# A change to a kernel

A Trainium2 kernel in raw Bass. Each change is traced through the code before it is run; then its result is given, and at the end why.

## The inputs

From the reference program:

~~~python
kernel_name = 'mk_seq_preln_d1_jaxref_r4_b929b8'
~~~

The reference program's inputs, by name, type and shape:

~~~text
L0_attn_x: float32 [4, 2048, 256]
L0_attn_W_in: float32 [1024, 256]
L0_attn_conv_w: float32 [512, 1, 4]
L0_attn_conv_b: float32 [512]
L0_attn_W_x: float32 [33, 512]
L0_attn_W_dt: float32 [512, 1]
L0_attn_b_dt: float32 [512]
L0_attn_A_log: float32 [16]
L0_attn_D: float32 [512]
L0_attn_W_out: float32 [256, 512]
L0_ffn_w1_w: float32 [1024, 256]
L0_ffn_w1_s: float32 [1024]
L0_ffn_w2_w: float32 [1024, 256]
L0_ffn_w2_s: float32 [1024]
L0_ffn_h1_w: float32 [1024, 1024]
L0_ffn_h1_s: float32 [1024]
L0_ffn_h2_w: float32 [1024, 1024]
L0_ffn_h2_s: float32 [1024]
L0_ffn_w3_w: float32 [256, 1024]
L0_ffn_w3_s: float32 [256]
~~~

## The kernel

This version passes the check below. Parts that the changes do not touch are left out, as marked.

~~~python
from contextlib import ExitStack
import concourse.bass as bass
from concourse import mybir
F32 = mybir.dt.float32
F32R = mybir.dt.float32r
I32 = mybir.dt.int32
ALU = mybir.AluOpType
ACT = mybir.ActivationFunctionType
P = 128
EPS = 1e-5
LOW = -40.0
HIGH = 40.0
T = 256
NT = T // P
TB = 512
NTB = TB // P
def program(nc, x, w_in, conv_w, conv_b, w_x, w_dt, b_dt, a_log, d_skip, w_out,
            w1, s1, w2, s2, h1, t1, h2, t2, w3, s3, x1_dram, out):
    BATCH, SEQ, DIM = x.shape
    DI = w_out.shape[0]
    TAPS = conv_w.shape[-1]
    NS = a_log.shape[0]
    HID = w1.shape[1]
    KD, ET, KH = DIM // P, DI // P, HID // P
    CHUNKS = BATCH * SEQ // T
    PER_SEQ = SEQ // T
    CB = BATCH * SEQ // TB
    HALO = TAPS - 1
# ... lines 29 to 31 left out
    ROW_B, ROW_C, ROW_DT = 0, 32, 64
# ... lines 33 to 37 left out
    with ExitStack() as ctx:
        def sb(name, shape, dt=F32, where=ctx):
            return where.enter_context(nc.sbuf_tensor(name, shape, dt))
        def sem(name):
            return ctx.enter_context(nc.semaphore(name))
        ident = sb("ident", [P, P])
# ... lines 44 to 51 left out
        a_only = ctx.enter_context(ExitStack())
        w_in_sb = sb("w_in_sb", [P, KD, 2 * DI], where=a_only)
        w_x_sb = sb("w_x_sb", [P, ET, P], where=a_only)
        w_out_sb = sb("w_out_sb", [P, ET, DIM], where=a_only)
        conv_w_sb = sb("conv_w_sb", [P, ET, TAPS], where=a_only)
        conv_b_sb = sb("conv_b_sb", [P, ET], where=a_only)
        w_dt_sb = sb("w_dt_sb", [P, ET], where=a_only)
        b_dt_sb = sb("b_dt_sb", [P, ET], where=a_only)
        d_sb = sb("d_sb", [P, ET], where=a_only)
        neg_a = sb("neg_a", [P, NS], where=a_only)
        conv_diag = sb("conv_diag", [P, ET, TAPS, P], where=a_only)
        d_diag = sb("d_diag", [P, ET, P], where=a_only)
        keep = sb("keep", [P, CHUNKS + 1], where=a_only)
        keep_next = sb("keep_next", [P, 2], where=a_only)
        x_sb = sb("x_sb", [P, 2, NT, DIM], where=a_only)
        bn = sb("bn", [P, NT, 6], where=a_only)
        mv = sb("mv", [P, NT, 2], where=a_only)
        log_var = sb("log_var", [P, NT], where=a_only)
        rstd = sb("rstd", [P, NT], where=a_only)
        xn = sb("xn", [P, NT, DIM], where=a_only)
        xnT = sb("xnT", [P, KD, T], where=a_only)
        xp = sb("xp", [P, ET, HALO + T], where=a_only)
        sig = sb("sig", [P, ET, T], where=a_only)
# ... lines 75 to 92 stand in the diff
        low_found = sb("low_found", [P, 1], I32, where=a_only)
        not_exact = sb("not_exact", [P, 1], where=a_only)
        ones = sb("ones", [P, 1], where=a_only)
        a_only.close()
        xb = sb("xb", [P, 2, NTB, DIM])
# ... lines 98 to 101 left out
        xn_b = sb("xn_b", [P, NTB, DIM])
        silu_b = sb("silu_b", [P, 2, TB])
        prod_b = sb("prod_b", [P, NTB, DIM])
        out_sb = sb("out_sb", [P, 2, NTB, DIM])
# ... lines 106 to 108 left out
        high = {name: sb(f"{name}_high", shape, F32R) for name, shape in row_shapes.items()}
        low = {name: sb(f"{name}_low", shape, F32R) for name, shape in row_shapes.items()}
# ... lines 111 to 120 stand in the diff
        setup = sem("setup")
        a_ready = sem("a_ready")
# ... lines 123 to 125 left out
        stats_ready = sem("stats_ready")
        logvar_done = sem("logvar_done")
# ... lines 128 to 134 stand in the diff
        zmin_ready = sem("zmin_ready")
        soft_step = sem("soft_step")
        dt_ready = sem("dt_ready")
        u_ready = sem("u_ready")
        decay_ready = sem("decay_ready")
        ub_ready = sem("ub_ready")
        scan_done = sem("scan_done")
        carry_ready = sem("carry_ready")
# ... lines 143 to 153 stand in the diff
        def after(eng, s, value):
# ... lines 155 to 213 stand in the diff
            act.wait_ge(step, base + 2)
            nc.scalar.activation(dst, dst, ACT.Exp, scale=-1.0).then_inc(step, 1)
        RING = 6
# ... lines 217 to 219 left out
        J_OUT = J_H2 + KH
# ... lines 221 to 260 left out
        def on_flag(eng, pass_b):
            eng.wait_ge(flag_ready, 1)
            value = eng.value_load(flag[0:1, 0:1])
# ... lines 264 to 283 left out
        def _(sp):
            sp.dma_start(w_in_sb[:], w_in.rearrange("(k p) n -> p k n", p=P)).then_inc(weights_in, 16)
            sp.dma_start(conv_w_sb[:], conv_w.rearrange("(e p) o k -> p e (o k)", p=P)).then_inc(weights_in, 16)
            for dst, src in ((conv_b_sb, conv_b), (w_dt_sb, w_dt), (b_dt_sb, b_dt), (d_sb, d_skip)):
                sp.dma_start(dst[:], src).then_inc(weights_in, 16)
            sp.dma_start(neg_a[:], a_log.rearrange("(o n) -> o n", o=1).to_broadcast([P, NS])).then_inc(weights_in, 16)
            sp.dma_start(w_out_sb[:], w_out.rearrange("(k p) n -> p k n", p=P)).then_inc(weights_in, 16)
            sp.wait_ge(setup, 6)
            w_x_rows = w_x.rearrange("(k p) n -> p k n", p=P)
            sp.dma_start(w_x_sb[:, :, ROW_B:ROW_B + NS], w_x_rows[:, :, 0:NS]).then_inc(weights_in, 16)
            sp.dma_start(w_x_sb[:, :, ROW_C:ROW_C + NS], w_x_rows[:, :, NS:2 * NS]).then_inc(weights_in, 16)
            with nc.allow_non_contiguous_dma(reason="the one column of dt, once"):
                sp.dma_start(w_x_sb[:, :, ROW_DT:ROW_DT + 1], w_x_rows[:, :, 2 * NS:]).then_inc(weights_in, 16)
            def both(first, first_value, second, second_value):
                values = [v if isinstance(v, int) else sp.snap(v) for v in (first_value, second_value)]
                sp.wait_ge(setup, 6)
                after(sp, first, values[0])
                after(sp, second, values[1])
            def load_x(c, par):
                both(xn_ready, c - 1, x_in, 16 * c)
                sp.dma_start(x_sb[:, par:par + 1], x_rows[:, bass.ds(c, 1)]).then_inc(x_in, 16)
            def load_res(c, par):
                both(x1_ready, c - 1, xres_in, 16 * c)
                sp.dma_start(x_res[:, par:par + 1], x_rows[:, bass.ds(c, 1)]).then_inc(xres_in, 16)
            def store_x1(c, par):
                both(x1_ready, c + 1, x1_out, 16 * c)
                sp.dma_start(x1_rows[:, bass.ds(c, 1)], x1_sb[:, par:par + 1]).then_inc(x1_out, 16)
            load_x(0, 0)
            load_x(1, 1)
            load_res(0, 0)
            load_res(1, 1)
            for dst, src in ((full["w1"], w1), (full["w2"], w2), (full["h1"], h1), (full["h2"], h2), (full["w3"], w3)):
                sp.dma_start(dst[:], src.rearrange("(k p) n -> p k n", p=P)).then_inc(mlp_weights_in, 16)
            for k, s in enumerate((s1, s2, t1, t2)):
                sp.dma_start(scales[:, k], s).then_inc(mlp_weights_in, 16)
            sp.dma_start(s3_row[:], s3.rearrange("(o n) -> o n", o=1).to_broadcast([P, DIM])).then_inc(mlp_weights_in, 16)
            load_x(2, 0)
            load_x(3, 1)
# ... lines 322 to 330 stand in the diff
            for c in (CHUNKS - 2, CHUNKS - 1):
                store_x1(c, c % 2)
            sp.wait_ge(x1_out, 16 * CHUNKS)
            sp.wait_ge(carry_ready, NS * CHUNKS)
# ... lines 335 to 337 left out
            def body(c, par, more):
                if more:
                    load_b(c + 1, 1 - par)
                both(out_ready, c + 1, out_stored, 16 * c)
                sp.dma_start(out_rows[:, bass.ds(c, 1)], out_sb[:, par:par + 1]).then_inc(out_stored, 16)
            def pass_b(exact):
                load_b(0, 0)
                bodies_b(sp, body)
# ... lines 346 to 348 left out
        def _(pool):
            nc.gpsimd.memset(w_x_sb[:], 0.0).then_inc(setup, 1)
            nc.gpsimd.memset(ident[:], 1.0).then_inc(setup, 1)
# ... lines 352 to 354 left out
            nc.gpsimd.memset(xp[:], 0.0).then_inc(setup, 1)
            pool.wait_ge(setup, 6)
            nc.gpsimd.affine_select(out=ident[:], in_=ident[:], compare_op=ALU.is_equal, fill=0.0, base=0,
                                    pattern=[[-1, P]], channel_multiplier=1).then_inc(setup, 1)
# ... lines 359 to 365 stand in the diff
                pool.wait_ge(u_ready, c + 1)
                pool.wait_ge(keep_ready, c + 1)
                def carry_out(n):
                    pool.wait_ge(scan_done, NS * c + n + 1)
                    nc.gpsimd.tensor_tensor(carry[:, n, :], h[:, n % 2, :, T - 1],
# ... lines 371 to 377 stand in the diff
                                            ALU.mult).then_inc(ub_ready, 1)
                    if n >= 1:
# ... lines 380 to 386 stand in the diff
                    nc.gpsimd.tensor_copy(rounded["h2"][:], full["h2"][:]).then_inc(rounded_pool, 1)
            on_flag(pool, pass_b)
        @block.scalar
        def _(act):
            nc.scalar.preload_act_table_set("natural_log_exp_and_others")
            act.wait_ge(weights_in, 16 * 11)
            nc.scalar.activation(neg_a[:], neg_a[:], ACT.Exp).then_inc(a_ready, 1)
            act.wait_ge(diag_ready, 1)
            act.wait_ge(setup, 8)
            def after_setup(s, value):
                value = value if isinstance(value, int) else act.snap(value)
                act.wait_ge(setup, 8)
# ... lines 399 to 451 stand in the diff
                nc.scalar.activation(keep_next[:, par:par + 1], keep[:, bass.ds(c + 1, 1)], ACT.Copy).then_inc(keep_ready, 1)
                for n in range(NS):
# ... lines 454 to 464 stand in the diff
                nc.scalar.activation(log_var_b[:], mv_b[:, :, 1], ACT.Ln, bias=eps[:, 0:1]).then_inc(logvar_b_done, 1)
                act.wait_ge(logvar_b_done, c + 1)
                nc.scalar.activation(rstd_b[:], log_var_b[:], ACT.Exp, scale=-0.5).then_inc(rstd_b_ready, 1)
            def take(job, dst, func, scale, done):
                bank, place, of_bank = job
                act.wait_ge(ring_full, place + 1)
                nc.scalar.activation(dst, ring[bank], func, scale=scale).then_inc(ring_taken[bank], 1)
                act.wait_ge(ring_taken[bank], of_bank + 1)
                act.sem_inc(done, 1)
            def take_wide(job, row, slot, func, scale):
                after(act, rows_split, row - WIDE + 1)
                take(job, wide[:, slot], func, scale, wide_ready)
            def turned_rows(c, par, exact):
                for d in range(KD):
                    if exact:
                        take_wide(turn_job(c, d), split_turn(c, d), wide_turn_slot(par, d), ACT.Copy, 1.0)
                    else:
                        take(turn_job(c, d), whole["xnT_b"][:, d], ACT.Copy, 1.0, xnT_b_ready)
            def high_gated(c, par, o):
                row = split_job(c, o)
                act.wait_ge(wide_ready, row + 1)
                nc.scalar.activation(high["act1"][:, o], wide[:, wide_slot(par, o)], ACT.Copy).then_inc(high_ready, 1)
            def pass_b(exact):
                def body(c, par, more):
                    for o in range(KH):
                        if not exact:
                            after(act, gated_ready, KH * c + o - 1)
                        elif o >= 2:
                            act.wait_ge(wide_ready, split_job(c, o - 2) + 1)
                        take(ring_job(c, J_L1 + 2 * o), silu_b[:, o % 2], ACT.Silu, scales[:, 0, o:o + 1], silu_b_ready)
                        if exact and o >= 1:
                            high_gated(c, par, o - 1)
                    if exact:
                        high_gated(c, par, KH - 1)
                    if more:
                        rstd_of(c + 1)
                    for o in range(KH):
                        if exact:
                            take_wide(ring_job(c, J_H1 + o), split_job(c, S_H1 + o), wide_slot(par, S_H1 + o), ACT.Gelu, scales[:, 2, o:o + 1])
                        else:
                            take(ring_job(c, J_H1 + o), whole["act2"][:, o], ACT.Gelu, scales[:, 2, o:o + 1], hidden1_ready)
                    if more:
                        turned_rows(c + 1, 1 - par, exact)
                    for o in range(KH):
                        if exact:
                            slot = wide_slot(par, S_H2 + o - (0 if more else KD))
                            take_wide(ring_job(c, J_H2 + o), split_job(c, S_H2 + o), slot, ACT.Gelu, scales[:, 3, o:o + 1])
                        else:
                            take(ring_job(c, J_H2 + o), whole["act1"][:, o], ACT.Gelu, scales[:, 3, o:o + 1], hidden2_ready)
                if exact:
                    nc.scalar.activation(rounded["w3"][:], full["w3"][:], ACT.Copy).then_inc(rounded_act, 1)
                rstd_of(0)
                turned_rows(0, 0, exact)
                bodies_b(act, body)
            on_flag(act, pass_b)
        @block.vector
        def _(dve):
# ... lines 522 to 524 left out
            nc.vector.tensor_scalar(neg_a[:], neg_a[:], -1.0, None, ALU.mult)
            for e in range(ET):
                for k in range(TAPS):
# ... lines 528 to 535 stand in the diff
                    last.then_inc(bn_done, 1)
                    dve.wait_ge(setup, 8)
                    dve.wait_ge(bn_done, c + 1)
# ... lines 539 to 587 stand in the diff
                    dve.wait_ge(ub_ready, NS * c + n + 1)
                    for q in range(NT):
# ... lines 590 to 602 stand in the diff
                                                       op0=ALU.mult, op1=ALU.add).then_inc(y_added[q], 1)
                recur(0)
                for n in range(NS):
                    if n + 1 < NS:
# ... lines 607 to 609 left out
                    if isinstance(c, int) and c == 0 and n >= 2:
                        look_at_weights(2 * (n - 2))
                        look_at_weights(2 * (n - 2) + 1)
            pieces = [full[name][:].rearrange("p k n -> p (k n)")[:, at:at + PIECE].bitcast(I32)
                      for name, shape in mlp_shapes.items() for at in range(0, shape[1] * shape[2], PIECE)]
            assert len(pieces) + 2 <= 2 * NS - 2 and len(pieces) + 3 == FLAG_STEPS
            def look_at_weights(step):
# ... lines 617 to 627 left out
                elif step == last_or + 1:
                    nc.vector.tensor_scalar(low_bits, low_bits, LOW_MASK, None, ALU.bitwise_and).then_inc(flag_step, 1)
                elif step == last_or + 2:
# ... lines 631 to 637 stand in the diff
            def stats_b(c, par):
# ... lines 639 to 647 left out
            def normalize_b(c, par):
                dve.wait_ge(rstd_b_ready, c + 1)
                for q in range(NTB):
                    last = nc.vector.tensor_scalar(xn_b[:, q], xb[:, par, q], mv_b[:, q, 0:1], rstd_b[:, q:q + 1],
                                                   ALU.subtract, ALU.mult)
                last.then_inc(xn_b_ready, 1)
            def gate(c, par, o, exact):
                bank, place, of_bank = ring_job(c, J_L1 + 2 * o + 1)
                dve.wait_ge(silu_b_ready, KH * c + o + 1)
                dve.wait_ge(ring_full, place + 1)
                if exact:
                    row = split_job(c, o)
                    after(dve, rows_split, row - WIDE + 1)
                    dst = wide[:, wide_slot(par, o)]
                else:
                    dst = whole["act1"][:, o]
                nc.vector.scalar_tensor_tensor(out=dst, in0=ring[bank], scalar=scales[:, 1, o:o + 1], in1=silu_b[:, o % 2],
                                               op0=ALU.mult, op1=ALU.mult).then_inc(ring_taken[bank], 1)
                dve.wait_ge(ring_taken[bank], of_bank + 1)
                dve.sem_inc(wide_ready if exact else gated_ready, 1)
            def take_high(row, slot, dst):
                dve.wait_ge(wide_ready, row + 1)
                nc.vector.tensor_copy(dst, wide[:, slot]).then_inc(high_ready, 1)
            def take_low(row, slot, high_part, dst):
                dve.wait_ge(high_ready, row + 1)
                nc.vector.tensor_tensor(dst, wide[:, slot], high_part.bitcast(F32), ALU.subtract).then_inc(rows_split, 1)
# ... lines 674 to 681 left out
            def pass_b(exact):
                def body(c, par, more):
                    if more:
                        stats_b(c + 1, 1 - par)
                    for o in range(KH):
                        gate(c, par, o, exact)
                        if exact and o >= 1:
                            low_gated(c, par, o - 1)
                    if exact:
                        low_gated(c, par, KH - 1)
                    if more:
                        normalize_b(c + 1, 1 - par)
                    if exact:
                        for o in range(KH):
                            split("act2", o, split_job(c, S_H1 + o), wide_slot(par, S_H1 + o))
                        if more:
                            split_turned(c + 1, 1 - par)
                        for o in range(KH):
                            split("act1", o, split_job(c, S_H2 + o), wide_slot(par, S_H2 + o - (0 if more else KD)))
                    for j in range(NTB // 2):
                        bank, place, of_bank = ring_job(c, J_OUT + j)
                        dve.wait_ge(ring_full, place + 1)
                        nc.vector.tensor_tensor(prod_b[:, 2 * j:2 * j + 2], ring[bank].rearrange("p (n d) -> p n d", n=2),
                                                s3_row[:].rearrange("p (o d) -> p o d", o=1).to_broadcast([P, 2, DIM]),
                                                ALU.mult).then_inc(ring_taken[bank], 1)
                        dve.wait_ge(ring_taken[bank], of_bank + 1)
                    after(dve, out_stored, 16 * (c - 1))
                    nc.vector.tensor_tensor(out_sb[:, par], prod_b[:], xb[:, par], ALU.add).then_inc(out_ready, 1)
# ... lines 710 to 716 left out
                bodies_b(dve, body)
            on_flag(dve, pass_b)
        @block.tensor
        def _(pe):
            pe.wait_ge(weights_in, 16 * 11)
            pe.wait_ge(setup, 8)
# ... lines 723 to 789 stand in the diff
                    for q in range(NT):
                        after(pe, y_added[q], NS * c + n)
                        for e in range(ET):
                            last = nc.tensor.transpose(turned[q][:, e * P:(e + 1) * P], h[:, n % 2, e, q * P:(q + 1) * P], ident[:])
                        last.then_inc(turn_full[q], 1)
                    between(n)
                    if n % 2 == 0:
                        k = n // 2 + 2
                        if k < PAIRS:
                            pair_rows(c, par, k)
                        elif more:
                            pair_rows(c + 1, 1 - par, k - PAIRS)
# ... lines 802 to 808 stand in the diff
            pe.wait_ge(mlp_weights_in, 16 * 10)
            def free(job):
                bank, place, of_bank = job
                after(pe, ring_taken[bank], of_bank)
                return ring[bank]
            def turn_rows(c):
                pe.wait_ge(xn_b_ready, c + 1)
                for d in range(KD):
                    bank = free(turn_job(c, d))
                    for q in range(NTB):
                        last = nc.tensor.transpose(bank[:, q * P:(q + 1) * P], xn_b[:, q, d * P:(d + 1) * P], ident[:])
                    last.then_inc(ring_full, 1)
            def pass_b(exact):
# ... lines 822 to 830 left out
                def layer(c, job0, weights, rows, first_split, rows_ready):
                    first = RING // 2
# ... lines 833 to 845 left out
                def body(c, par, more):
                    if exact:
                        pe.wait_ge(rows_split, split_turn(c, KD - 1) + 1)
                    else:
                        pe.wait_ge(xnT_b_ready, KD * (c + 1))
                    parts = parts_of("xnT_b")
                    for o in range(KH):
                        for j, weights in enumerate((weights_of("w1"), weights_of("w2"))):
                            bank = free(ring_job(c, J_L1 + 2 * o + j))
                            for d in range(KD):
                                for i, part in enumerate(parts):
                                    last = nc.tensor.matmul(bank, weights[:, d, o * P:(o + 1) * P], part[:, d],
                                                            start=(d + i == 0), stop=(d == KD - 1 and i == len(parts) - 1))
                            last.then_inc(ring_full, 1)
                    layer(c, J_H1, weights_of("h1"), "act1", 0, gated_ready)
                    if more:
                        turn_rows(c + 1)
                    if exact and isinstance(c, int) and c == 0:
                        pe.wait_ge(rounded_pool, 1)
                        pe.wait_ge(rounded_act, 1)
                    layer(c, J_H2, weights_of("h2"), "act2", S_H1, hidden1_ready)
                    banks_of = [free(ring_job(c, J_OUT + j)) for j in range(NTB // 2)]
                    parts = parts_of("act1")
                    w3_of = weights_of("w3")
                    for half in range(2):
                        for k in range(KH):
                            if half == 0:
                                wait_row(c, k, S_H2, hidden2_ready)
                            for j, bank in enumerate(banks_of):
                                q = 2 * j + half
                                for i, part in enumerate(parts):
                                    last = nc.tensor.matmul(bank[:, half * DIM:(half + 1) * DIM], part[:, k, q * P:(q + 1) * P], w3_of[:, k],
                                                            start=(k + i == 0), stop=(k == KH - 1 and i == len(parts) - 1))
                                if half == 1 and k == KH - 1:
                                    last.then_inc(ring_full, 1)
# ... lines 881 to 911 left out
~~~

## The check

Each version is built for the chip and then run in the instruction-level simulator with its race detector on. The run must end, and the outputs must be finite and agree with the reference within bounds. A version can fail by a data race, a semaphore race, a deadlock, NaN or inf, wrong values, a read of memory that it has not written, or a refusal by the build. The simulator fills memory that was never written with NaN and refuses most reads of bytes that still belong to an earlier tile. The race detector takes semaphore waits and drains, with what follows from them, as order. Queue order serves between TensorE's matmuls and transposes, except in the row-tile case below; on another engine it does not order a compute instruction's write after an earlier compute instruction's read, whatever the distance. It also counts as data races, when nothing orders them, two engines on one PSUM bank and 32-partition quadrant, reads included; two matmuls from different row tiles of one tiling mode into one bank and quadrant; and two Pool instructions in which different Q7 cores both read or both write the same 16 partitions, the cores being counted from each operand's start partition. A wait on an engine's compute instruction covers its earlier compute instructions. Most reads of SBUF or PSUM bytes last written under another tensor's name are refused, padding included.

## Change 1, to the kernel above

~~~diff
--- before.py
+++ after.py
@@ -75,18 +75,19 @@
         xc = sb("xc", [P, ET, T], where=a_only)
         ssm = sb("ssm", [P, 2, T], where=a_only)
         c_tok = sb("c_tok", [P, 2, NT, NS], where=a_only)
-        z = sb("z", [P, ET, T], where=a_only)
-        soft = sb("soft", [P, ET, T], where=a_only)
         dt = sb("dt", [P, 2, ET, T], where=a_only)
         u = sb("u", [P, 2, ET, T], where=a_only)
         b_row = sb("b_row", [P, 2, 2, T], where=a_only)
         ub = sb("ub", [P, 2, ET, T], where=a_only)
+        decay = sb("decay", [P, 2, ET, T], where=a_only)
         h = sb("h", [P, 2, ET, T], where=a_only)
         carry = sb("carry", [P, NS, ET], where=a_only)
         acc = sb("acc", [P, 2, NT, DI], where=a_only)
         gsig = sb("gsig", [P, NT, DI], where=a_only)
         g = sb("g", [P, NT, DI], where=a_only)
         gT = gsig[:].rearrange("p n d -> p (n d)").rearrange("p (e t) -> p e t", t=T)
+        z = g[:].rearrange("p n d -> p (n d)").rearrange("p (e t) -> p e t", t=T)
+        soft = sig
         low_bits = gsig[:].rearrange("p n d -> p (n d)").bitcast(I32)
         x_res = sb("x_res", [P, 2, NT, DIM], where=a_only)
         x1_sb = sb("x1_sb", [P, 2, NT, DIM], where=a_only)
@@ -111,10 +112,10 @@
         WIDE = 4
         wide = sb("wide", [P, WIDE, TB])
         banks = ctx.enter_context(nc.psum_tensor("banks", [P, 8, 512], F32))
-        decay = [banks[:, 2 * s:2 * s + 2, :].rearrange("p b t -> p (b t)").rearrange("p (e t) -> p e t", t=T) for s in range(2)]
-        turned = [banks[:, 4 + n, :] for n in range(NT)]
-        front_bank = banks[:, 6, :]
-        post_bank = banks[:, 7, :]
+        turned = [banks[:, n, :] for n in range(NT)]
+        front_banks = [banks[:, 2 + n, :] for n in range(2)]
+        post_banks = [banks[:, 4 + n, :] for n in range(3)]
+        pair_bank = banks[:, 7, :]
         ring = [banks[:, n, :] for n in range(6)]
         weights_in = sem("weights_in")
         mlp_weights_in = sem("mlp_weights_in")
@@ -128,7 +129,7 @@
         rstd_ready = sem("rstd_ready")
         xn_ready = sem("xn_ready")
         front_full = sem("front_full")
-        front_taken = sem("front_taken")
+        front_taken = {eng: sem(f"front_taken_{eng}") for eng in ("act", "dve")}
         halo_ready = sem("halo_ready")
         silu_step = sem("silu_step")
         xc_ready = sem("xc_ready")
@@ -143,11 +144,14 @@
         keep_ready = sem("keep_ready")
         turn_full = [sem(f"turn_full{n}") for n in range(NT)]
         y_added = [sem(f"y_added{n}") for n in range(NT)]
+        pair_full = sem("pair_full")
+        pair_taken = sem("pair_taken")
         gm_ready = sem("gm_ready")
         gate_step = sem("gate_step")
         g_ready = sem("g_ready")
-        post_full = sem("post_full")
-        post_taken = sem("post_taken")
+        g_turned = sem("g_turned")
+        gT_ready = sem("gT_ready")
+        y_out_full = sem("y_out_full")
         xres_in = sem("xres_in")
         x1_ready = sem("x1_ready")
         x1_out = sem("x1_out")
@@ -155,59 +159,49 @@
             if not (isinstance(value, int) and value <= 0):
                 eng.wait_ge(s, value)
         FJ = 10
-        F_XN, F_XP, F_CONV, F_SSM, F_C, F_DT, F_ACC = 0, 1, 3, 5, 6, 7, 8
-        PE_FRONT = {2: 0, 3: 1, 4: 2, 5: 3, 6: 4, 9: 5, 10: 6, 11: 7, 12: 8, 14: 9}
-        PE_POST = {5: 0, 7: 1, 9: 2}
-        PJ = 3
+        F_XN, F_XP, F_CONV, F_SSM, F_DT, F_C, F_ACC = 0, 1, 3, 5, 6, 7, 8
+        TAKER = {k: "dve" if k in (F_CONV, F_CONV + 1, F_DT) else "act" for k in range(FJ)}
+        PE_FRONT = {0: [F_XP], 1: [F_XP + 1], 2: [F_CONV], 3: [F_CONV + 1], 7: [F_SSM], 8: [F_DT], 9: [F_C], 10: [F_ACC], 11: [F_ACC + 1]}
+        PE_LN = 13
         PAIRS = NS // 2
+        def front_bank(k):
+            return front_banks[k % 2]
         def front_job(c, k):
             return FJ * c + k
-        def post_bank_order(post, more):
-            order = []
-            for n in range(NS):
-                if post and n in PE_POST:
-                    order.append(("p", PE_POST[n]))
-                if n % 2 == 0 and (more or n // 2 + 2 < PAIRS):
-                    order.append(("b", n // 2 + 2))
-            return {job: at for at, job in enumerate(order)}
-        LONG, SHORT = PAIRS + PJ, PAIRS
-        def post_bank_base(c):
-            return 2 if isinstance(c, int) and c == 0 else 2 + SHORT + LONG * (c - 1)
-        def post_bank_job(c, job):
-            first, last = (isinstance(c, int) and c == n for n in (0, CHUNKS - 1))
-            return post_bank_base(c) + post_bank_order(not first, not last)[job]
-        def pair_job(c, k):
-            if k >= 2:
-                return post_bank_job(c, ("b", k))
-            if isinstance(c, int) and c == 0:
-                return k
-            return post_bank_job(c - 1, ("b", PAIRS + k))
-        def post_job(c, j):
-            if isinstance(c, int) and c == CHUNKS - 1:
-                return post_bank_base(c) + LONG - 2 + j
-            return post_bank_job(c + 1, ("p", j))
-        def bodies(front, scan, post, start, eng):
-            def body(c, par, has_front, has_post):
+        def wait_taken(eng, c, k):
+            c, k = c + k // FJ, k % FJ
+            taker = TAKER[k]
+            before = sum(TAKER[i] == taker for i in range(k))
+            each = sum(t == taker for t in TAKER.values())
+            after(eng, front_taken[taker], each * c + before + 1 if not (isinstance(c, int) and c < 0) else 0)
+        def bodies(norm, front, scan, post, start, eng):
+            def body(c, par, has_norm, has_front, has_post):
                 def between(n):
                     if has_post:
                         post(c - 1, 1 - par, n)
                     if has_front:
                         front(c + 1, 1 - par, n)
+                    if has_norm:
+                        norm(c + 2, par, n)
                 scan(c, par, between, has_front)
+            for n in range(NS):
+                norm(0, 0, n)
             for n in range(NS):
                 front(0, 0, n)
             start()
-            body(0, 0, True, False)
-            body(1, 1, True, True)
+            for n in range(NS):
+                norm(1, 1, n)
+            body(0, 0, True, True, False)
+            body(1, 1, True, True, True)
             with eng.Fori(1, CHUNKS // 2 - 1) as pair:
-                body(2 * pair, 0, True, True)
-                body(2 * pair + 1, 1, True, True)
-            body(CHUNKS - 2, 0, True, True)
-            body(CHUNKS - 1, 1, False, True)
+                body(2 * pair, 0, True, True, True)
+                body(2 * pair + 1, 1, True, True, True)
+            body(CHUNKS - 2, 0, False, True, True)
+            body(CHUNKS - 1, 1, False, False, True)
             for n in range(NS):
                 post(CHUNKS - 1, 1, n)
         def sigmoid(dst, src, ready, value, step, base, act):
-            act.wait_ge(ready, value)
+            after(act, ready, value)
             nc.scalar.activation(dst, src, ACT.Exp, scale=-1.0).then_inc(step, 1)
             act.wait_ge(step, base + 1)
             nc.scalar.activation(dst, dst, ACT.Ln, bias=1.0).then_inc(step, 1)
@@ -322,9 +316,9 @@
             with sp.Fori(1, CHUNKS // 2 - 1) as pair:
                 for k in range(2):
                     c = 2 * pair + k
+                    load_x(c + 2, k)
                     store_x1(c - 2, k)
                     load_res(c, k)
-                    load_x(c + 2, k)
             for c in (CHUNKS - 2, CHUNKS - 1):
                 store_x1(c - 2, c % 2)
                 load_res(c, c % 2)
@@ -359,7 +353,7 @@
             nc.gpsimd.memset(keep[:, 0:CHUNKS:PER_SEQ], 0.0).then_inc(setup, 1)
             pool.wait_ge(setup, 8)
             def front(c, par, n):
-                if n == NS - 1:
+                if n == 13:
                     pool.wait_ge(dt_ready, c + 1)
                     nc.gpsimd.tensor_tensor(u[:, par], dt[:, par], xc[:], ALU.mult).then_inc(u_ready, 1)
             def scan(c, par, between, more):
@@ -371,7 +365,7 @@
                                             keep_next[:, par:par + 1].to_broadcast([P, ET]), ALU.mult).then_inc(carry_ready, 1)
                 for n in range(NS):
                     if n % 2 == 0:
-                        pool.wait_ge(post_taken, pair_job(c, n // 2) + 1)
+                        pool.wait_ge(pair_taken, PAIRS * c + n // 2 + 1)
                     after(pool, scan_done, NS * c + n - 1)
                     nc.gpsimd.tensor_tensor(ub[:, n % 2], u[:, par],
                                             b_row[:, (n // 2) % 2, n % 2:n % 2 + 1, :].to_broadcast([P, ET, T]),
@@ -380,7 +374,7 @@
                         carry_out(n - 1)
                     between(n)
                 carry_out(NS - 1)
-            bodies(front, scan, lambda c, par, n: None, lambda: None, pool)
+            bodies(lambda c, par, n: None, front, scan, lambda c, par, n: None, lambda: None, pool)
             pool.wait_ge(mlp_weights_in, 16 * 10)
             def pass_b(exact):
                 if exact:
@@ -399,53 +393,55 @@
                 after(act, s, value)
             def take_front(c, k, dst, src):
                 act.wait_ge(front_full, front_job(c, k) + 1)
-                nc.scalar.activation(dst, src, ACT.Copy).then_inc(front_taken, 1)
+                nc.scalar.activation(dst, src, ACT.Copy).then_inc(front_taken["act"], 1)
             def take_acc(c, par, q):
                 after(act, gm_ready, c - 1)
-                take_front(c, F_ACC + q, acc[:, par, q], front_bank)
+                take_front(c, F_ACC + q, acc[:, par, q], front_bank(F_ACC + q))
             def take_pair(c, k):
-                act.wait_ge(post_full, pair_job(c, k) + 1)
+                act.wait_ge(pair_full, PAIRS * c + k + 1)
                 after(act, ub_ready, NS * c + 2 * k - 2)
-                nc.scalar.activation(b_row[:, k % 2], post_bank.rearrange("p (n t) -> p n t", n=2), ACT.Copy).then_inc(post_taken, 1)
-            def front(c, par, n):
-                if n == 2:
+                nc.scalar.activation(b_row[:, k % 2], pair_bank.rearrange("p (n t) -> p n t", n=2), ACT.Copy).then_inc(pair_taken, 1)
+            def norm(c, par, n):
+                if n == 12:
                     act.wait_ge(stats_ready, c + 1)
                     nc.scalar.activation(log_var[:], mv[:, :, 1], ACT.Ln, bias=eps[:, 0:1]).then_inc(logvar_done, 1)
                     act.wait_ge(logvar_done, c + 1)
                     nc.scalar.activation(rstd[:], log_var[:], ACT.Exp, scale=-0.5).then_inc(rstd_ready, 1)
-                if n == 4:
-                    take_front(c, F_XN, xnT[:].rearrange("p k t -> p (k t)"), front_bank)
-                if n == 5:
+            def front(c, par, n):
+                if n == 0:
+                    take_front(c, F_XN, xnT[:].rearrange("p k t -> p (k t)"), front_bank(F_XN))
+                if n == 3:
                     act.wait_ge(front_full, front_job(c, F_XP) + 1)
                     goes_on = keep[:, 0:1] if isinstance(c, int) and c == 0 else keep_next[:, 1 - par:2 - par]
                     after(act, keep_ready, c)
                     nc.scalar.activation(xp[:, :, 0:HALO], xp[:, :, T:T + HALO], ACT.Copy,
                                          scale=goes_on).then_inc(halo_ready, 1)
                     act.wait_ge(halo_ready, c + 1)
-                if n in (5, 7):
-                    j = (n - 5) // 2
-                    take_front(c, F_XP + j, xp[:, 2 * j:2 * j + 2, HALO:], front_bank.rearrange("p (e t) -> p e t", e=2))
-                if n == 9:
-                    sigmoid(sig[:], xc[:], front_taken, front_job(c, F_CONV) + 2, silu_step, 3 * c, act)
+                if n in (3, 4):
+                    j = n - 3
+                    take_front(c, F_XP + j, xp[:, 2 * j:2 * j + 2, HALO:], front_bank(F_XP + j).rearrange("p (e t) -> p e t", e=2))
+                if n == 7:
+                    sigmoid(sig[:], xc[:], front_taken["dve"], 3 * c + 2, silu_step, 3 * c, act)
+                if n == 10:
+                    take_front(c, F_SSM, ssm[:, par], front_bank(F_SSM)[:, 0:T])
                 if n == 11:
-                    take_front(c, F_SSM, ssm[:, par], front_bank[:, 0:T])
-                if n == 12:
-                    take_front(c, F_C, c_tok[:, par], front_bank[:, 0:NT * P].rearrange("p (n r) -> p n r", n=NT)[:, :, ROW_C:ROW_C + NS])
-                if n == 14:
                     act.wait_ge(zmin_ready, c + 1)
                     nc.scalar.activation(soft[:], soft[:], ACT.Exp).then_inc(soft_step, 1)
                     act.wait_ge(soft_step, 2 * c + 1)
                     nc.scalar.activation(soft[:], soft[:], ACT.Ln, bias=1.0).then_inc(soft_step, 1)
+                if n == 13:
+                    take_front(c, F_C, c_tok[:, par], front_bank(F_C)[:, 0:NT * P].rearrange("p (n r) -> p n r", n=NT)[:, :, ROW_C:ROW_C + NS])
+                if n in (14, 15):
+                    take_acc(c, par, n - 14)
                 if n == 15:
-                    take_acc(c, par, 0)
                     take_pair(c, 0)
             def post(c, par, n):
-                if n == 3:
+                if n == 5:
                     sigmoid(gsig[:], g[:], gm_ready, c + 1, gate_step, 3 * c, act)
-                if n in (7, 9):
-                    j = (n - 7) // 2
-                    act.wait_ge(post_full, post_job(c, j) + 1)
-                    nc.scalar.activation(gT[:, 2 * j:2 * j + 2], post_bank.rearrange("p (e t) -> p e t", e=2), ACT.Copy).then_inc(post_taken, 1)
+                if n in (8, 9):
+                    j = n - 8
+                    act.wait_ge(g_turned, 2 * c + j + 1)
+                    nc.scalar.activation(gT[:, 2 * j:2 * j + 2], post_banks[j].rearrange("p (e t) -> p e t", e=2), ACT.Copy).then_inc(gT_ready, 1)
             def scan(c, par, between, more):
                 act.wait_ge(dt_ready, c + 1)
                 after_setup(carry_ready, NS * (c - 1))
@@ -454,11 +450,9 @@
                     if n % 2 == 1:
                         take_pair(c, (n + 1) // 2) if n < NS - 1 else None
                     after(act, scan_done, NS * c + n - 1)
-                    nc.scalar.activation(decay[n % 2], dt[:, par], ACT.Exp, scale=neg_a[:, n:n + 1]).then_inc(decay_ready, 1)
-                    if n == 1:
-                        take_acc(c, par, 1)
+                    nc.scalar.activation(decay[:, n % 2], dt[:, par], ACT.Exp, scale=neg_a[:, n:n + 1]).then_inc(decay_ready, 1)
                     between(n)
-            bodies(front, scan, post, lambda: None, act)
+            bodies(norm, front, scan, post, lambda: None, act)
             act.wait_ge(mlp_weights_in, 16 * 10)
             def rstd_of(c):
                 act.wait_ge(stats_b_ready, c + 1)
@@ -528,8 +522,8 @@
                     nc.vector.tensor_scalar(conv_diag[:, e, k], ident[:], conv_w_sb[:, e, k:k + 1], None, ALU.mult)
                 last = nc.vector.tensor_scalar(d_diag[:, e], ident[:], d_sb[:, e:e + 1], None, ALU.mult)
             last.then_inc(diag_ready, 1)
-            def front(c, par, n):
-                if n == 0:
+            def norm(c, par, n):
+                if n == 6:
                     dve.wait_ge(x_in, 16 * (c + 1))
                     for q in range(NT):
                         last = nc.vector.bn_stats(bn[:, q], x_sb[:, par, q])
@@ -539,49 +533,49 @@
                     for q in range(NT):
                         last = nc.vector.bn_aggr(mv[:, q], bn[:, q])
                     last.then_inc(stats_ready, 1)
-                if n == 1:
+                if n == 11:
                     dve.wait_ge(rstd_ready, c + 1)
                     for q in range(NT):
                         last = nc.vector.tensor_scalar(xn[:, q], x_sb[:, par, q], mv[:, q, 0:1], rstd[:, q:q + 1],
                                                        ALU.subtract, ALU.mult)
                     last.then_inc(xn_ready, 1)
-                if n in (6, 7):
-                    j = n - 6
+            def front(c, par, n):
+                if n in (2, 3):
+                    j = n - 2
                     dve.wait_ge(front_full, front_job(c, F_CONV + j) + 1)
                     for i in range(2):
                         e = 2 * j + i
-                        last = nc.vector.tensor_scalar(xc[:, e], front_bank[:, i * T:(i + 1) * T], conv_b_sb[:, e:e + 1],
+                        last = nc.vector.tensor_scalar(xc[:, e], front_bank(F_CONV + j)[:, i * T:(i + 1) * T], conv_b_sb[:, e:e + 1],
                                                        LOW, ALU.add, ALU.max)
-                    last.then_inc(front_taken, 1)
-                if n == 8:
+                    last.then_inc(front_taken["dve"], 1)
+                if n == 5:
                     dve.wait_ge(silu_step, 3 * c + 3)
                     nc.vector.tensor_tensor(xc[:], xc[:], sig[:], ALU.mult).then_inc(xc_ready, 1)
-                if n == 12:
+                if n == 7:
+                    after(dve, g_turned, 2 * (c - 1))
                     dve.wait_ge(front_full, front_job(c, F_DT) + 1)
                     for e in range(ET):
-                        last = nc.vector.tensor_scalar(z[:, e], front_bank[:, 0:T], w_dt_sb[:, e:e + 1], b_dt_sb[:, e:e + 1], ALU.mult, ALU.add)
-                    last.then_inc(front_taken, 1)
-                    dve.wait_ge(front_taken, front_job(c, F_DT) + 1)
+                        last = nc.vector.tensor_scalar(z[:, e], front_bank(F_DT)[:, 0:T], w_dt_sb[:, e:e + 1], b_dt_sb[:, e:e + 1], ALU.mult, ALU.add)
+                    last.then_inc(front_taken["dve"], 1)
+                    dve.wait_ge(front_taken["dve"], 3 * (c + 1))
                     nc.vector.tensor_scalar(soft[:], z[:], HIGH, None, ALU.min).then_inc(zmin_ready, 1)
-                if n == 13:
+                if n == 9:
                     dve.wait_ge(soft_step, 2 * c + 2)
                     nc.vector.tensor_tensor(dt[:, par], z[:], soft[:], ALU.max).then_inc(dt_ready, 1)
             def post(c, par, n):
-                if n == 1:
+                if n == 0:
                     for q in range(NT):
                         dve.wait_ge(y_added[q], NS * (c + 1))
                     nc.vector.tensor_scalar(g[:], acc[:, par], LOW, None, ALU.max).then_inc(gm_ready, 1)
-                if n == 3:
+                if n == 4:
                     dve.wait_ge(gate_step, 3 * c + 3)
                     nc.vector.tensor_tensor(g[:], g[:], gsig[:], ALU.mult).then_inc(g_ready, 1)
-                if n == 10:
-                    dve.wait_ge(post_full, post_job(c, 2) + 1)
+                if n == 13:
+                    dve.wait_ge(y_out_full, c + 1)
                     dve.wait_ge(xres_in, 16 * (c + 1))
                     after(dve, x1_out, 16 * (c - 1))
-                    nc.vector.tensor_tensor(x1_sb[:, par].rearrange("p n d -> p (n d)"), post_bank,
+                    nc.vector.tensor_tensor(x1_sb[:, par].rearrange("p n d -> p (n d)"), post_banks[2],
                                             x_res[:, par].rearrange("p n d -> p (n d)"), ALU.add).then_inc(x1_ready, 1)
-                    dve.wait_ge(x1_ready, c + 1)
-                    dve.sem_inc(post_taken, 1)
             def scan(c, par, between, more):
                 def recur(n):
                     dve.wait_ge(decay_ready, NS * c + n + 1)
@@ -590,13 +584,13 @@
                         after(dve, turn_full[q], NS * c + n - 1)
                     after(dve, carry_ready, NS * c + n - 1)
                     for e in range(ET):
-                        last = nc.vector.tensor_tensor_scan(h[:, n % 2, e], decay[n % 2][:, e], ub[:, n % 2, e],
+                        last = nc.vector.tensor_tensor_scan(h[:, n % 2, e], decay[:, n % 2, e], ub[:, n % 2, e],
                                                             carry[:, n, e:e + 1], ALU.mult, ALU.add)
                     last.then_inc(scan_done, 1)
                 def add_y(n):
                     for q in range(NT):
                         if n == 0:
-                            dve.wait_ge(front_taken, front_job(c, F_ACC) + q + 1)
+                            wait_taken(dve, c, F_ACC + q)
                         dve.wait_ge(turn_full[q], NS * c + n + 1)
                         after(dve, y_added[q], NS * c + n)
                         nc.vector.scalar_tensor_tensor(out=acc[:, par, q], in0=turned[q], scalar=c_tok[:, par, q, n:n + 1], in1=acc[:, par, q],
@@ -631,7 +625,7 @@
                     nc.vector.tensor_reduce(low_found[:], low_bits, mybir.AxisListType.X, ALU.max).then_inc(flag_step, 1)
                 else:
                     nc.vector.tensor_scalar(not_exact[:], low_found[:], 0.0, None, ALU.not_equal).then_inc(flag_step, 1)
-            bodies(front, scan, post, lambda: None, dve)
+            bodies(norm, front, scan, post, lambda: None, dve)
             dve.wait_ge(count_ready, 1)
             nc.vector.tensor_copy(flag[:], ring[0][0:1, 0:1]).then_inc(flag_ready, 1)
             dve.wait_ge(mlp_weights_in, 16 * 10)
@@ -723,67 +717,76 @@
             pe.wait_ge(diag_ready, 1)
             def select(row):
                 return ident[:, row:row + 1].to_broadcast([P, P])
-            def front(c, par, n):
-                job = PE_FRONT.get(n)
-                if job is None:
-                    return
-                after(pe, front_taken, front_job(c, job))
-                if job == F_XN:
+            def norm(c, par, n):
+                if n == PE_LN:
+                    wait_taken(pe, c, F_XN - 2)
                     pe.wait_ge(xn_ready, c + 1)
                     for q in range(NT):
                         for d in range(KD):
-                            last = nc.tensor.transpose(front_bank[:, d * T + q * P:d * T + (q + 1) * P], xn[:, q, d * P:(d + 1) * P], ident[:])
-                elif job < F_CONV:
+                            last = nc.tensor.transpose(front_bank(F_XN)[:, d * T + q * P:d * T + (q + 1) * P], xn[:, q, d * P:(d + 1) * P], ident[:])
+                    last.then_inc(front_full, 1)
+            def front(c, par, n):
+                for job in PE_FRONT.get(n, []):
+                    front_work(c, par, job)
+            def front_work(c, par, job):
+                bank = front_bank(job)
+                wait_taken(pe, c, job - 2)
+                if job in (F_XP, F_XP + 1):
+                    if job == F_XP:
+                        wait_taken(pe, c, F_XN)
                     for j in range(2):
                         e = 2 * (job - F_XP) + j
                         for d in range(KD):
-                            last = nc.tensor.matmul(front_bank[:, j * T:(j + 1) * T], w_in_sb[:, d, e * P:(e + 1) * P], xnT[:, d],
+                            last = nc.tensor.matmul(bank[:, j * T:(j + 1) * T], w_in_sb[:, d, e * P:(e + 1) * P], xnT[:, d],
                                                     start=(d == 0), stop=(d == KD - 1))
-                elif job < F_SSM:
+                elif job in (F_CONV, F_CONV + 1):
+                    if job == F_CONV:
+                        wait_taken(pe, c, F_XP + 1)
                     for j in range(2):
                         e = 2 * (job - F_CONV) + j
                         for tap in range(TAPS):
-                            last = nc.tensor.matmul(front_bank[:, j * T:(j + 1) * T], conv_diag[:, e, tap], xp[:, e, tap:tap + T],
+                            last = nc.tensor.matmul(bank[:, j * T:(j + 1) * T], conv_diag[:, e, tap], xp[:, e, tap:tap + T],
                                                     start=(tap == 0), stop=(tap == TAPS - 1))
                 elif job == F_SSM:
                     pe.wait_ge(xc_ready, c + 1)
                     for e in range(ET):
-                        last = nc.tensor.matmul(front_bank[:, 0:T], w_x_sb[:, e], xc[:, e], start=(e == 0), stop=(e == ET - 1))
+                        last = nc.tensor.matmul(bank[:, 0:T], w_x_sb[:, e], xc[:, e], start=(e == 0), stop=(e == ET - 1))
+                elif job == F_DT:
+                    wait_taken(pe, c, F_SSM)
+                    last = nc.tensor.matmul(bank[:, 0:T], select(ROW_DT), ssm[:, par], start=True, stop=True)
                 elif job == F_C:
                     for q in range(NT):
-                        last = nc.tensor.transpose(front_bank[:, q * P:(q + 1) * P], ssm[:, par, q * P:(q + 1) * P], ident[:])
-                elif job == F_DT:
-                    last = nc.tensor.matmul(front_bank[:, 0:T], select(ROW_DT), ssm[:, par], start=True, stop=True)
+                        last = nc.tensor.transpose(bank[:, q * P:(q + 1) * P], ssm[:, par, q * P:(q + 1) * P], ident[:])
                 else:
                     q = job - F_ACC
                     for d in range(KD):
-                        nc.tensor.matmul(front_bank, xnT[:, d, q * P:(q + 1) * P], w_in_sb[:, d, DI:2 * DI], start=(d == 0), stop=False)
+                        nc.tensor.matmul(bank, xnT[:, d, q * P:(q + 1) * P], w_in_sb[:, d, DI:2 * DI], start=(d == 0), stop=False)
                     for e in range(ET):
-                        last = nc.tensor.matmul(front_bank[:, e * P:(e + 1) * P], xc[:, e, q * P:(q + 1) * P], d_diag[:, e],
+                        last = nc.tensor.matmul(bank[:, e * P:(e + 1) * P], xc[:, e, q * P:(q + 1) * P], d_diag[:, e],
                                                 start=False, stop=(e == ET - 1))
                 last.then_inc(front_full, 1)
             def post(c, par, n):
-                job = PE_POST.get(n)
-                if job is None:
-                    return
-                pe.wait_ge(post_taken, post_job(c, job))
-                if job < 2:
+                if n == 6:
                     pe.wait_ge(g_ready, c + 1)
-                    for i in range(2):
-                        e = 2 * job + i
-                        for q in range(NT):
-                            last = nc.tensor.transpose(post_bank[:, i * T + q * P:i * T + (q + 1) * P], g[:, q, e * P:(e + 1) * P], ident[:])
-                else:
+                    for j in range(2):
+                        for i in range(2):
+                            e = 2 * j + i
+                            for q in range(NT):
+                                last = nc.tensor.transpose(post_banks[j][:, i * T + q * P:i * T + (q + 1) * P], g[:, q, e * P:(e + 1) * P], ident[:])
+                        last.then_inc(g_turned, 1)
+                if n == 12:
+                    pe.wait_ge(gT_ready, 2 * (c + 1))
+                    after(pe, x1_ready, c)
                     for q in range(NT):
                         for e in range(ET):
-                            last = nc.tensor.matmul(post_bank[:, q * DIM:(q + 1) * DIM], gT[:, e, q * P:(q + 1) * P], w_out_sb[:, e],
+                            last = nc.tensor.matmul(post_banks[2][:, q * DIM:(q + 1) * DIM], gT[:, e, q * P:(q + 1) * P], w_out_sb[:, e],
                                                     start=(e == 0), stop=(e == ET - 1))
-                last.then_inc(post_full, 1)
+                    last.then_inc(y_out_full, 1)
             def pair_rows(c, par, k):
-                after(pe, post_taken, pair_job(c, k))
+                after(pe, pair_taken, PAIRS * c + k)
                 for j in range(2):
-                    last = nc.tensor.matmul(post_bank[:, j * T:(j + 1) * T], select(ROW_B + 2 * k + j), ssm[:, par], start=True, stop=True)
-                last.then_inc(post_full, 1)
+                    last = nc.tensor.matmul(pair_bank[:, j * T:(j + 1) * T], select(ROW_B + 2 * k + j), ssm[:, par], start=True, stop=True)
+                last.then_inc(pair_full, 1)
             def scan(c, par, between, more):
                 for n in range(NS):
                     pe.wait_ge(scan_done, NS * c + n + 1)
@@ -802,7 +805,7 @@
             def start():
                 pair_rows(0, 0, 0)
                 pair_rows(0, 0, 1)
-            bodies(front, scan, post, start, pe)
+            bodies(norm, front, scan, post, start, pe)
             pe.wait_ge(flag_step, FLAG_STEPS)
             last = nc.tensor.matmul(ring[0][0:1, 0:1], not_exact[:], ones[:], start=True, stop=True)
             last.then_inc(count_ready, 1)
~~~

### Trace

1. The diff in order.
 - `z`, `soft` (4 KiB each) go. `decay` [P,2,ET,T] (8 KiB) arrives in SBUF. `z` views `g`, and `soft = sig`.
 - PSUM: turned 0-1, front 2-3, post 4-6, pair 7.
 - `front_taken` splits into act and dve. New: `pair_full/taken`, `g_turned`, `gT_ready`, `y_out_full`.
 - F_DT and F_C swap. `TAKER`, `wait_taken`, a `norm` stage two chunks ahead.
 - `sigmoid` uses `after`; SP moves `load_x` first; Pool's u moves to n=13.
 - ACT, DVE and PE stages get new n values and waits.

2. Space: ET=4 and T=256, so 8192 bytes go and 8192 arrive. Offsets after `decay`, such as `x1_sb`, do not move. The total is unchanged.

3. Does `wait_taken` count correctly? ACT takes jobs 0,1,2,5,7,8,9 (7 per chunk), DVE takes 3,4,6 (3 per chunk). XN(c) waits for job -2, which is job 8 of c-1: act >= 7(c-1)+6. SSM waits for job 3: dve >= 3c+1. DT waits for job 4: dve 3c+2, and also SSM: act 7c+4. ACC waits for job 6: dve 3c+3. ACC+1 waits for job 7: act 7c+5. At c=0 the negative chunk gives 0 and no wait. FJ is even, so bank parity holds across chunks. `front_full` rises in job order: PE issues XN(c+2) at n=13, after ACC+1(c+1) at n=11.

4. Other PSUM banks. Banks 0-1: transposes wait `y_added[q]`. Bank 7: `pair_taken` PAIRS*c+k precedes the write; the copy waits `pair_full` one higher. Bank 6: `after(pe, x1_ready, c)`. Banks 4-5: PE waits `g_ready` c+1; DVE's product waited `gate_step` 3c+3, an ACT instruction later than the gT copy of c-1. No bank is shared unordered.

5. The end of pass A: PE writes `ring[0]`, bank 0, formerly decay. Could DVE still read `turned[0]`? The last post made PE wait `g_ready`, and DVE passed `y_added[q]` >= NS*CHUNKS before it. Banks 4-5 in the ring: PE waited `gT_ready` 2*CHUNKS. Both are ordered.

6. Can z destroy a live g? In body c, front(c+1) writes z at n=7 after `g_turned` 2c, the full count of post(c-1). DVE reads z for dt at n=9. gm(c) overwrites g in body c+1 after `y_added` NS*(c+1), from DVE instructions later than dt. In body 0, z(1) follows dt(0): `decay_ready` carries ACT's wait on `dt_ready`. The last post has no later front, but `y_out_full` at n=13 of the last body covers PE's reads of g(CHUNKS-2). The bytes keep the name `g`.

7. sig and soft. `xc*sig` (DVE n=5) is read before soft is written (n=7): `front_full` F_DT comes after SSM, which waited `xc_ready`. ACT rewrites sig for c+1 in body c, after `dt_ready` c+1 at the head of scan. The dt read of soft is behind that wait. The z-to-min RAW has `front_taken["dve"]` >= 3(c+1).

8. gsig: sigmoid(c) waits `gm_ready` c+1. DVE issued gm after `y_out_full` c, so PE's gT reads are finished. The gT copy waits `g_turned`, hence `g_ready`, hence the product's read.

9. SBUF decay: ACT writes slot n%2 after `scan_done` NS*c+n-1, the count that recur(n-2) gives. At n=0 that is recur(14) of c-1. The scan's operands are legal.

10. The norm stage. A new bn_stats follows `rstd_ready`, which followed the old bn_aggr. mv: `bn_done` c+1 covers the earlier xn computation. xn: norm(c+2) writes at n=11, after DVE waited for conv of c+1, later on PE than XN(c+1). xnT: ACT waits XN's `front_full`, issued after ACC of the previous chunk. Start-up: load_x(1) needs only x_in 16, so norm(1) has its data.

11. xc, dt, u, ssm, acc. xc(c+1) is written at n=2 after recur(0), whose `ub_ready` covers Pool's u(c). ACC overwrite at ACT n=14 has `gm_ready` c for front(c+1). ssm and c_tok alternate by par, and their readers of c-1 are past. xp and halo are written after `front_full` XP, later than the previous conv.

12. SP: in the loop's c=2, load_x(4) waits `xn_ready` 3, given by norm(2) in body 0. The next iteration's load_x(5) stands behind `x1_ready` 1, from body 1, and is needed in body 3 n=6. No cycle. The last load in the loop is CHUNKS-1.

13. Can ACT run ahead as needed? PE n=2 needs ACT n=4: decay(4) needs 3 scans, and recur(2) is done. DVE n=4 needs ACT n=5: 4 scans. DVE n=5 needs ACT n=7: 6 scans, and recur(6) was issued. PE n=8 needs ACT n=10: 9 scans, and PE n=8 itself waited `scan_done` 9. DVE n=9 needs ACT n=11: 10 scans. PE n=11 needs ACT n=13: 12 scans, and pair 7 came at PE n=10. PE n=14 needs take_pair(c+1,0) at ACT n=15: 14 scans. All hold.

14. The tightest: DVE at n=7 waits F_DT, which PE issues in between(8). Before that PE transposes h(8), needing 9 scans and `y_added` NS*c+8, from add_y(7). recur(8) would be issued before between(7) if recur(n+1) leads. Whether add_y(7) also precedes between(7) is in lines 607-609, left out. If it followed, DVE would wait on PE and PE on add_y(7): a cycle. The printed PE, ACT and Pool loops do the step's transposes, `decay` and `ub` before `between(n)`. The printed lines therefore show no cycle, but this is the open point.

15. In front(0) there is no scan: PE DT waits ACT n=10, which waits PE's SSM and so DVE n=5; DVE n=7 then proceeds. PE ACC+1 waits ACT n=13, after `zmin_ready`. take_pair(0,0) waits start(), which PE reaches. It drains.

16. Weighing: aliases, banks and counts close. The riskiest new access is z over g, closed by `after(dve, g_turned, 2 * (c - 1))`. The remaining risk is a deadlock at n=7, depending on unseen lines. The forecast is a pass.

Verdict before the run: it passes the check (chance of passing: 80 in 100).

### Result

The version passed the check.

## Why change 1 passed

A near version deadlocked:

~~~text
DeadlockException: Deadlock detected!
simulate(): machine quiescent with 45 timeline(s) still parked — deadlock:
  core 0 I-372: parked on SemWait { wait: SyncWait { sync_type: semaphore, id: 125, ant_name: Some("keep_ready"), wait_mode: sem_ge_imm, wait_value: Some(1), wait_reg: None }, receive_overhead_ns: 8 }
  core 0 I-3863: parked on SemWait { wait: SyncWait { sync_type: semaphore, id: 109, ant_name: Some("rstd_ready"), wait_mode: sem_ge_imm, wait_value: Some(2), wait_reg: None }, receive_overhead_ns: 7 }
[cut]
~~~

From that version to this one:

~~~diff
--- before.py
+++ after.py
@@ -189,7 +189,7 @@
             for n in range(NS):
                 front(0, 0, n)
+            start()
             for n in range(NS):
                 norm(1, 1, n)
-            start()
             body(0, 0, True, True, False)
             body(1, 1, True, True, True)
~~~

The easiest place to break is start-up, where `start()` stands before the loop over `norm(1, 1, n)`. ACT ends `front(0, 0, 15)` with `take_pair(0, 0)`, which waits `pair_full` >= 1. Only PE's `start()` raises it, through `pair_rows(0, 0, 0)`. In the passing order PE reaches that after `front(0, 0, n)`, with no wait on chunk 1. ACT's copy then gives `pair_taken` 1, which lets `pair_rows(0, 0, 1)` go.

The near version put `norm(1, 1, n)` first. PE at n=13 then waits `xn_ready` >= 2. DVE gives that at n=11 only after `rstd_ready` >= 2. ACT gives that at n=12 of `norm(1)`, but is still inside `take_pair(0, 0)`, waiting for PE. The cycle is PE, DVE, ACT, PE.

The message shows the wait for `rstd_ready` 2, which matches DVE's. The one for `keep_ready` 1 is likely Pool, at the head of scan 0, downstream of ACT. The PE and ACT waits are not in the printed part and follow from the code.

The rule comes from the code: each engine meets its waits in program order, so the increment another engine needs must not stand behind a wait that depends on that engine's later work.

On a chip. No chip run of this version is shown, and a pass in the simulator leaves that open.

The trace in hindsight. The forecast was right. Step 15 came nearest: "take_pair(0,0) waits start(), which PE reaches". This is true, but it never says that `start()` stands ahead of `norm(1, 1, n)`, the order that decides it. Steps 6 to 8 close the aliases and step 3 the counts. Recounted, `wait_taken` gives 7(c-1)+6, 3c+1, 3c+2, 7c+4, 3c+3 and 7c+5, as written. Step 14 left open lines 607-609, the place of add_y(7) before `between(7)`; the pass shows that no deadlock arises there.

To carry over. When a pipeline stage is moved into the start-up sequence shared by all engines, trace the prologue engine by engine: an increment that another engine awaits, such as `pair_full` from `start()`, must come before any wait that depends on that engine's later work.
